# A change to a kernel

A Trainium2 kernel in raw Bass. Each change is traced through the code before it is run; then its result is given, and at the end why.

## The inputs

From the reference program:

~~~python
kernel_name = 'mk_prb_d1_jaxref_r8_e9d5bd'
_drawn_inputs = setup_inputs
def setup_inputs(seed: int=0):
    np.random.seed(seed)
    _w = jnp.asarray
    def _L0_attn_setup():
        import jax, jax.numpy as jnp
        import numpy as np
        EMB, KDIM, B, S = (128, 64, 8, 256)
        key = jax.random.key(seed)
        kx, kq, kk, kv1, kv2 = jax.random.split(key, 5)
        def xavier(k, shape):
            fan_in, fan_out = shape
            lim = (6.0 / (fan_in + fan_out)) ** 0.5
            return jax.random.uniform(k, shape, jnp.float32, -lim, lim)
        return {'x': jax.random.normal(kx, (B, S, EMB), jnp.float32), 'w_q': xavier(kq, (EMB, KDIM)), 'w_k': xavier(kk, (EMB, KDIM)), 'w_v1': xavier(kv1, (EMB, KDIM)), 'w_v2': xavier(kv2, (KDIM, EMB))}
    _L0_attn_in = _L0_attn_setup()
    def _L0_ffn_setup():
        import jax, jax.numpy as jnp
        import numpy as np
        E = 16
        H = 128
        F = 256
        TOP_K = 1
        B, S = (2, 128)
        key = jax.random.key(seed)
        ks = jax.random.split(key, 7)
        s = 0.02
        return {'hidden_states': jax.random.normal(ks[0], (B, S, H), jnp.float32), 'w_router': jax.random.normal(ks[1], (E, H), jnp.float32) * s, 'gate_up_proj': jax.random.normal(ks[2], (E, H, 2 * F), jnp.float32) * s, 'down_proj': jax.random.normal(ks[3], (E, F, H), jnp.float32) * s, 'w_gate': jax.random.normal(ks[4], (F, H), jnp.float32) * s, 'w_up': jax.random.normal(ks[5], (F, H), jnp.float32) * s, 'w_down': jax.random.normal(ks[6], (H, F), jnp.float32) * s}
    _L0_ffn_in = _L0_ffn_setup()
    _d = {'L0_attn_x': _L0_attn_in['x'], 'L0_attn_w_q': _L0_attn_in['w_q'], 'L0_attn_w_k': _L0_attn_in['w_k'], 'L0_attn_w_v1': _L0_attn_in['w_v1'], 'L0_attn_w_v2': _L0_attn_in['w_v2'], 'L0_ffn_w_router': _L0_ffn_in['w_router'], 'L0_ffn_gate_up_proj': _L0_ffn_in['gate_up_proj'], 'L0_ffn_down_proj': _L0_ffn_in['down_proj'], 'L0_ffn_w_gate': _L0_ffn_in['w_gate'], 'L0_ffn_w_up': _L0_ffn_in['w_up'], 'L0_ffn_w_down': _L0_ffn_in['w_down']}
    _x0 = _d['L0_attn_x']
    _d['L0_attn_x'] = jax.random.normal(jax.random.fold_in(jax.random.key(seed), 1), (4, 1024, 128), dtype=_x0.dtype)
    del _x0
    return _d
def setup_inputs(seed=0):
    import zlib
    import numpy as np
    out = dict(_drawn_inputs(seed))
    spreads = {}
    factors = {'L0_ffn_w_router': 8.0,
     'L0_ffn_gate_up_proj': 8.0,
     'L0_ffn_down_proj': 8.0,
     'L0_ffn_w_gate': 6.961,
     'L0_ffn_w_up': 6.905,
     'L0_ffn_w_down': 6.879}
    for name, (base, spread) in spreads.items():
        noise = np.random.default_rng([zlib.crc32(name.encode()), seed]).standard_normal(out[name].shape)
        drawn = base * np.exp(spread * noise) if base else spread * noise
        out[name] = jnp.asarray(drawn.astype(out[name].dtype))
    for name, factor in factors.items():
        out[name] = (out[name] * factor).astype(out[name].dtype)
    return out
~~~

## The kernel

This version passes the check below. Parts that the changes do not touch are left out, as marked.

~~~python
from contextlib import ExitStack
import numpy as np
import concourse.bass as bass
import concourse.mybir as mybir
from concourse.alu_op_type import AluOpType as ALU
ACT = mybir.ActivationFunctionType
AX = mybir.AxisListType
F32 = mybir.dt.float32
F32R = mybir.dt.float32r
BF16 = mybir.dt.bfloat16
I32 = mybir.dt.int32
U32 = mybir.dt.uint32
U16 = mybir.dt.uint16
P = 128
GT = 4
GC = GT * P
# ... lines 17 to 19 left out
def build(nc, x, w_small, w_gate_up, w_down, scratch, y_rows, out):
    B, S, EMB = x.shape
    NT = B * S // P
    NG = NT // GT
    BT = S // P
    BG = BT // GT
    NE, FE = w_down.shape[1], w_down.shape[2]
    KD = 64
    FC = FE // P
# ... lines 29 to 44 stand in the diff
        top = [(nc.sbuf_base + 31) // 32 * 32]
        def size(shape, dt):
# ... lines 47 to 50 left out
        def sb(name, shape, dt=F32):
            t = nc.alloc_sbuf_tensor_at(name, shape, dt, offset=top[0])
            top[0] += size(shape, dt)
            return t
# ... lines 55 to 66 left out
        vr_all = sb("vr_all", [P, NT, VR])
        weh = sb("weh", [P, NE, 2 * FE], F32R)
        we_raw = nc.alloc_sbuf_tensor_at("we_raw", [P, NE, 2 * FE], F32, offset=top[0])
# ... lines 70 to 75 stand in the diff
        onesb = sb("onesb", [P, P], BF16)
        chosen = sb("chosen", [P, P], BF16)
        per_row = sb("per_row", [P, P], BF16)
        starts_b = sb("starts_b", [P, NE], BF16)
        lastf = sb("lastf", [P, NE])
# ... lines 81 to 84 left out
        total, mean, diff, sq, m2, both, var, rstd = [sb(f"ln{i}", [P, BT]) for i in range(8)]
        minus_half = sb("minus_half", [P, GT])
        table_use = sb("table_use", [P, 1])
        highest, score = sb("highest", [P, NT]), sb("score", [P, NT])
# ... lines 89 to 103 left out
        k_raw = sb("k_raw", [P, S])
        k_hi, k_lo = sb("k_hi", [P, S], F32R), sb("k_lo", [P, S], F32R)
# ... lines 106 to 113 stand in the diff
                           + [(f"sg{c}", [P, GC], F32) for c in range(FC)]
                           + [(f"h{c}", [P, GC], F32) for c in range(FC)]
                           + [("hot_eq", [P, BT, NE], F32), ("hot_sel", [P, BT, NE], F32),
                              ("hot_first", [P, BT], F32), ("xt", [P, GC], F32)])
        xth, xtl, sg, h = a[:XB], a[XB:2 * XB], a[2 * XB:2 * XB + FC], a[2 * XB + FC:2 * XB + 2 * FC]
        hot_eq, hot_sel, hot_first, xt = a[2 * XB + 2 * FC:]
        h_last = [nc.alloc_sbuf_tensor_at(f"h_last{c}", [P, GC], F32, offset=at)
# ... lines 121 to 128 stand in the diff
                           + [(f"esg{q}", [P, 2, FE], F32) for q in range(2)]
                           + [(f"eh{q}", [P, 2, FE], F32) for q in range(2)]
                           + [(f"eht{q}", [P, 2, FC, P], F32) for q in range(2)])
# ... lines 132 to 137 left out
        big = [psum(f"big{n}", 2 * GC) for n in range(2)]
        mid = [psum(f"mid{n}", GC) for n in range(2)]
        acc = [psum(f"acc{n}", GC) for n in range(2)]
        def sem(name, n=None):
            if n is None:
                return ctx.enter_context(nc.semaphore(name))
            return [ctx.enter_context(nc.semaphore(f"{name}{i}")) for i in range(n)]
        x_group_loaded = sem("x_group_loaded", 2)
        x_loaded, we_loaded, wed_loaded = sem("x_loaded", B), sem("we_loaded", B), sem("wed_loaded")
        ws_loaded = sem("ws_loaded")
# ... lines 148 to 154 stand in the diff
        xth_ready, xtl_ready = sem("xth_ready", 2), sem("xtl_ready", 2)
        vr_done, vr_kept = sem("vr_done", 2), sem("vr_kept", 2)
        qk_done, qk_kept = sem("qk_done", 2), sem("qk_kept", 2)
        gu_done, sg_ready, h_ready = sem("gu_done", 2), sem("sg_ready", 2), sem("h_ready", 2)
        ffn_done, shared_added = sem("ffn_done"), sem("shared_added", 2)
        top_ready, tanh_ready, score_ready = sem("top_ready"), sem("tanh_ready"), sem("score_ready")
        hot_step, onehot_ready = sem("hot_step"), sem("onehot_ready")
        weh_ready, wel_ready = sem("weh_ready"), sem("wel_ready")
        tiles_summed, ranked, ranks_used = sem("tiles_summed"), sem("ranked"), sem("ranks_used")
        starts_step, table_step, counted = sem("starts_step"), sem("table_step"), sem("counted")
        slots_ready, experts_ready = sem("slots_ready"), sem("experts_ready")
        row_sent = sem("row_sent", FLY)
        raw_ready, q_hi_ready, q_lo_ready = sem("raw_ready"), sem("q_hi_ready"), sem("q_lo_ready")
        k_hi_ready, k_lo_ready, k_hi_pieces = sem("k_hi_ready"), sem("k_lo_ready"), sem("k_hi_pieces")
        s_done, max_ready, exp_done = sem("s_done"), sem("max_ready"), sem("exp_done")
        pt_done, pt_ready, pv_done = sem("pt_done"), sem("pt_ready"), sem("pv_done")
        rden_ready, att_added, out_written = sem("rden_ready"), sem("att_added", 2), sem("out_written")
        last_added = sem("last_added")
        xe_loaded, ids_kept, scores_kept = sem("xe_loaded", 2), sem("ids_kept"), sem("scores_kept")
        xet_done, xeh_ready, xel_ready = sem("xet_done"), sem("xeh_ready"), sem("xel_ready")
        egu_done, esg_ready, eh_ready = sem("egu_done"), sem("esg_ready"), sem("eh_ready")
        eht_done, eht_ready = sem("eht_done"), sem("eht_ready")
        ey_done, y_ready, y_sent = sem("ey_done"), sem("y_ready"), sem("y_sent", NY)
        y_back, y_summed, last_summed = sem("y_back", 2 * B), sem("y_summed"), sem("last_summed")
# ... lines 179 to 183 left out
        block = ctx.enter_context(nc.Block())
        def score_block(i):
# ... lines 186 to 193 stand in the diff
        def spread(ap, n):
            return ap[:, :, None].to_broadcast([ap.shape[0], ap.shape[1], n])
# ... lines 196 to 226 left out
        def _(sp):
# ... lines 228 to 235 left out
            sp.dma_start(ws_raw[:, :], w_small).then_inc(ws_loaded, 16)
            def load_weights(b):
                e = slice(b * EB, (b + 1) * EB)
# ... lines 239 to 244 stand in the diff
                load_weights(b)
            def load_raw(col):
                for half in range(2):
                    at_half = slice(half * KD, (half + 1) * KD)
                    sp.dma_start(q_raw[at_half, :], qk_all[0:KD, bass.ds(col, S)]).then_inc(raw_ready, 16)
                    sp.dma_start(k_raw[at_half, :], qk_all[KD:P, bass.ds(col, S)]
                                 ).then_inc(raw_ready, 16)
            def store(t):
                sp.dma_start(out_tiles[:, bass.ds(t, GT), :], res[:, bass.ds(t, GT), :]).then_inc(out_written, 16)
# ... lines 254 to 260 left out
            sp.dma_start(wed[:, :, :], w_down).then_inc(wed_loaded, 16)
# ... lines 262 to 270 left out
            sp.wait_ge(experts_ready, 1)
# ... lines 272 to 312 left out
        def _(pool):
# ... lines 314 to 358 left out
            def weights_lo(t):
                pool.wait_ge(weh_ready, ON_DVE + ((t + 1) * LOW_PIECE - 1) // (2 * FE) + 1)
                cols = slice(t * LOW_PIECE, (t + 1) * LOW_PIECE)
                experts = slice(ON_DVE, NE)
# ... lines 363 to 399 left out
            def last_keys_lo(first, stop, n):
                pool.wait_ge(k_hi_pieces, n)
                last = pool.tensor_tensor(k_lo[:, first:stop], k_raw[:, first:stop],
# ... lines 403 to 439 left out
        def _(dve):
# ... lines 441 to 451 left out
            def statistics_2(b, u=None):
                t, n0 = ln_tiles(b, u)
                dve.wait_ge(ln_step, n0 + (BT if u is None else GT))
                dve.tensor_tensor(total[:, t], mean_e[:, t], mean_o[:, t], ALU.add).then_inc(ln_step, 1)
                dve.tensor_tensor(diff[:, t], mean_e[:, t], mean_o[:, t], ALU.subtract).then_inc(ln_step, 1)
                dve.tensor_tensor(m2[:, t], m2_e[:, t], m2_o[:, t], ALU.add).then_inc(ln_step, 1)
            def statistics_3(b, u=None):
                t, n0 = ln_tiles(b, u)
                dve.wait_ge(ln_step, n0 + (BT if u is None else GT) + 3)
# ... lines 461 to 464 left out
            def statistics_4(b, u=None):
                t, n0 = ln_tiles(b, u)
                dve.wait_ge(ln_step, n0 + (BT if u is None else GT) + 5)
                dve.scalar_tensor_tensor(out=both[:, t], in0=sq[:, t], scalar=P / 4, in1=m2[:, t], op0=ALU.mult,
                                         op1=ALU.add).then_inc(ln_step, 1)
            def statistics_5(b, u=None):
                t, n0 = ln_tiles(b, u)
                dve.wait_ge(ln_step, n0 + (BT if u is None else GT) + 6)
                dve.tensor_scalar(var[:, t], both[:, t], 1.0 / P, EPS, ALU.mult, ALU.add).then_inc(var_ready, 1)
            def normalize(g):
# ... lines 475 to 477 left out
                for t in range(GT):
                    dve.tensor_scalar(flat(rows[:, bass.ds(t0 + t, 1), 0:P]), flat(res[:, bass.ds(t0 + t, 1), :]),
                                      mean[:, u * GT + t:u * GT + t + 1], rstd[:, u * GT + t:u * GT + t + 1],
                                      ALU.subtract, ALU.mult).then_inc(xn_ready[u], 1)
# ... lines 482 to 486 left out
            def hidden(g, c):
# ... lines 488 to 490 left out
                dve.tensor_tensor((h if g < NG - 1 else h_last)[c][:, :], sg[c][:, :], big[c][:, GC:2 * GC], ALU.mult).then_inc(h_ready[c], 1)
            def add_shared(g):
                b, u = g // 2, g % 2
                dve.wait_ge(ffn_done, FIRST + g + 1)
                r = flat(res[:, bass.ds(g * GT, GT), :])
# ... lines 496 to 503 stand in the diff
                t = bass.ds((2 * b + u) * GT, GT)
                dve.wait_ge(tanh_ready, 2 * b + u + 1)
                dve.tensor_scalar(rows[:, t, SCORE], score[:, t], 0.5, 0.5, ALU.mult, ALU.add).then_inc(score_ready, 1)
            def choose(b, part):
                t = bass.ds(b * BT, BT)
# ... lines 509 to 515 stand in the diff
                    dve.tensor_tensor(sel, eq, repeat(lastf[:, :], BT), ALU.mult).then_inc(hot_step, 1)
                if part == 2:
                    dve.wait_ge(hot_step, 3 * b + 2)
                    dve.tensor_reduce(first, sel, AX.X, ALU.max).then_inc(hot_step, 1)
                if part == 3:
                    dve.wait_ge(hot_step, 3 * b + 3)
                    dve.tensor_tensor(onehot[:, :, t].rearrange("p e t -> p t e"), sel, spread(first, NE),
                                      ALU.is_equal).then_inc(onehot_ready, 1)
# ... lines 524 to 530 left out
            statistics(0, range(GT, BT))
            for part in (statistics_2, statistics_3, statistics_4, statistics_5):
# ... lines 533 to 539 stand in the diff
            dve.wait_ge(x_loaded[1], 16)
            statistics(1, range(BT))
# ... lines 542 to 593 left out
            def split_q_lo(b, half):
                cols = slice(half * S // 2, (half + 1) * S // 2)
# ... lines 596 to 599 left out
            def split_k(b, half):
                cols = slice(half * S // 2, (half + 1) * S // 2)
# ... lines 602 to 629 left out
            def name_experts():
# ... lines 631 to 642 left out
                dve.scalar_tensor_tensor(out=step_experts[:, :], in0=pair_code[:, 0:NP + 2],
                                         scalar=float(1 << 2 * CODE), in1=pair_code[:, 2:NP + 4], op0=ALU.mult,
                                         op1=ALU.add).then_inc(experts_ready, 1)
# ... lines 646 to 671 left out
            def row_max(b, i):
                dve.wait_ge(s_done, FIRST + b * BT + i + 1)
                buf, at = score_block(i)
                dve.tensor_reduce(negmax[:, i:i + 1], buf[:, at:at + (i + 1) * P], AX.X, ALU.max,
                                  negate=True).then_inc(max_ready, 1)
# ... lines 677 to 681 left out
            def add_returned(g):
                tiles = slice(g * GT, (g + 1) * GT)
                if g < BG * (B - 1):
                    dve.wait_ge(att_added[g % BG], FIRST + g // BG + 1)
# ... lines 686 to 703 stand in the diff
                        in1=r, op0=ALU.mult, op1=ALU.add)
                    if last_half:
                        last.then_inc(last_added, 1)
                if not last_half:
                    last.then_inc(att_added[g], 1)
            def first_half(b, first):
                if first:
                    for i in range(BT - 2):
                        row_max(b, i)
                        if i == 1:
                            add_shared(NG - 3)
                        if i == GT:
# ... lines 716 to 724 stand in the diff
                if not first:
# ... lines 726 to 731 left out
            def second_half(b, following):
                if b == B - 1:
                    for g in DVE_ORDER[:BG]:
                        add_returned(g)
                if b == B - 2 and following is not None:
                    for i in range(GT, BT - 1):
                        row_max(following, i)
                    return
                sums(b)
                if following is None:
                    add_attention(b, 0)
                    if b == B - 1:
                        for g in DVE_ORDER[BG:-1]:
                            add_returned(g)
                    return
                split_k(following, 0)
                split_q_lo(following, 0)
                add_attention(b, 0)
                row_max(following, 0)
                split_q_lo(following, 1)
                row_max(following, 1)
                split_k(following, 1)
                for i in range(2, BT - 2):
                    row_max(following, i)
                    if i < BT - 3:
                        weights_lo(3 * b + i + 2)
# ... lines 758 to 769 left out
            def expert_hidden(p, q, m):
                dve.wait_ge(esg_ready, p + 1)
                n = used(p)
                for v in range(n):
                    last = dve.scalar_tensor_tensor(out=eh[q][:, v, :], in0=esg[q][:, v, :],
# ... lines 775 to 777 left out
                last.then_inc(eh_ready, 1)
# ... lines 779 to 791 left out
            def rows_lo(p, q):
                dve.wait_ge(xeh_ready, p + 1)
                n = used(p)
                dve.tensor_tensor(flat(xel[q][:, 0:n, :]), rows_at(p)[:, 0:n * P],
                                  flat(xeh[q][:, 0:n, :]).bitcast(F32), ALU.subtract).then_inc(xel_ready, 1)
# ... lines 797 to 809 left out
        def _(act):
            def keep_xt(g):
# ... lines 812 to 816 left out
                act.copy(xt[:, :], acc[u][:, :]).then_inc(xt_kept[u], 1)
# ... lines 818 to 820 left out
                act.copy(xth[g % XB][:, :], xt[:, :]).then_inc(xth_ready[u], 1)
# ... lines 822 to 830 stand in the diff
                act.copy(qk_all[:, g * GC:(g + 1) * GC], mid[1][:, :]).then_inc(qk_kept[u], 1)
            def gate(g, c):
                act.wait_ge(gu_done[c], g + 1)
                act.wait_ge(h_ready[c], FIRST + g)
                act.activation(sg[c][:, :], big[c][:, 0:GC], ACT.Silu).then_inc(sg_ready[c], 1)
            def score_tanh(g):
                t = slice(g * GT, (g + 1) * GT)
                act.wait_ge(top_ready, g + 1)
                act.activation(score[:, t], highest[:, t], ACT.Tanh, scale=0.5).then_inc(tanh_ready, 1)
            def weights_hi(e):
                act.wait_ge(we_loaded[e // EB], 16)
                act.copy(flat(weh[:, e:e + 1, :]), flat(we_raw[:, e:e + 1, :])).then_inc(weh_ready, 1)
# ... lines 843 to 854 left out
            def split_q_hi(b, half):
                cols = slice(half * S // 2, (half + 1) * S // 2)
                act.wait_ge(raw_ready, 64 * b + 64)
                act.wait_ge(s_done, FIRST + b * BT)
                act.mul(q_hl[:, cols], q_raw[:, cols], float(KD) ** -0.5).then_inc(q_hi_ready, 1)
            def load_table(function):
                act.activation(table_use[:, :], minus_half[:, 0:1], function)
# ... lines 862 to 870 stand in the diff
            keep_qk(0)
# ... lines 872 to 899 left out
            def exp(b, i):
                act.wait_ge(max_ready, b * BT + i + 1)
                if not (isinstance(b, int) and b == 0):
                    act.wait_ge(pt_done, FIRST + (b - 1) * STEPS + (i if i < GT else GT + i) + 1)
                act.wait_ge(rden_ready, FIRST + b)
                buf, at = score_block(i)
                act.activation(prob[i][:, 0:(i + 1) * P], buf[:, at:at + (i + 1) * P], ACT.Exp,
                               bias=negmax[:, i:i + 1], accum_out=den[:, i:i + 1]).then_inc(exp_done, 1)
            def rows_hi(p, q):
                act.wait_ge(xet_done, p + 1)
                n = used(p)
                act.copy(flat(xeh[q][:, 0:n, :]), rows_at(p)[:, 0:n * P]).then_inc(xeh_ready, 1)
# ... lines 912 to 919 stand in the diff
                        exp(b, i)
                    for n in range(GT):
                        keep_pt(b, n)
                        if n < GT - 1:
                            exp(b, GT + n + 1)
                elif b == B - 1:
                    keep_pt(b, 0)
                    keep_pt(b, 1)
                    exp(b, BT - 1)
                    keep_pt(b, 2)
# ... lines 930 to 940 stand in the diff
                    for n in range(GT + 1, LATER + 1):
                        keep_pt(b, n)
                    rows_hi(0, 0)
                    rows_hi(1, 1)
                    return
                if b == B - 2:
                    for n in range(LATER + 2, STEPS):
# ... lines 948 to 961 stand in the diff
                if p == 5:
                    split_q_hi(B - 1, 1)
            phase_c(first_half, second_half)
            load_table(ACT.Silu)
            def expert_gate(p, q, m, loop):
# ... lines 967 to 970 left out
                for v in range(n):
                    last = act.activation(esg[q][:, v, :], big[q][:, v * GC:v * GC + FE], ACT.Silu,
                                          scale=slot_score[:, m, v:v + 1])
                last.then_inc(esg_ready, 1)
            def keep_rows(p, q, sent, r=None):
# ... lines 976 to 981 left out
                act.copy(flat(y[r][:, 0:n, :]), acc[0][:, 0:n * P]).then_inc(y_ready, 1)
# ... lines 983 to 1008 left out
        def _(pe):
# ... lines 1010 to 1014 left out
            def small(a0, a1):
                return wsh[:, a0 - QK0:a1 - QK0], wsl[:, a0 - QK0:a1 - QK0]
            def warm_up(n):
                for _ in range(n):
# ... lines 1019 to 1026 stand in the diff
                    pe.wait_ge(xn_ready[u], b * GT + t + 1)
                    last = pe.transpose(acc[u][:, t * P:(t + 1) * P], rows[:, g * GT + t, 0:P], identf[:, :])
                last.then_inc(xt_done[u], 1)
# ... lines 1030 to 1038 stand in the diff
                b, u = g // 2, g % 2
                pe.wait_ge(xtl_ready[u], b + 1)
                pe.wait_ge(qk_kept[1 - u], FIRST + b + u)
                product(mid[1][:, :], small(QK0, QK0 + P), (xth[g % XB][:, :], xtl[g % XB][:, :])
                        ).then_inc(qk_done[u], 1)
            def gate_up(g, c, between=None):
                pe.wait_ge(h_ready[c], FIRST + g)
                for n, w0 in enumerate((GATE0, UP0)):
                    last = product(big[c][:, n * GC:(n + 1) * GC], small(w0 + c * P, w0 + (c + 1) * P),
                                   (xth[g % XB][:, :], xtl[g % XB][:, :]))
                    if between and n == 0:
                        between()
# ... lines 1051 to 1059 stand in the diff
                for t in range(GT):
                    for c in range(FC):
                        cols = slice(t * P, (t + 1) * P)
                        last = pe.matmul(acc[u][:, cols], (h if g < NG - 1 else h_last)[c][:, cols],
                                         ws_raw[:, DOWN0 + c * P:DOWN0 + (c + 1) * P], start=c == 0,
                                         stop=c == FC - 1)
                    if between and t == GT // 2 - 1:
# ... lines 1067 to 1079 stand in the diff
            project_qk(0)
            gate_up(0, 0)
# ... lines 1082 to 1093 left out
            def count():
                pe.wait_ge(const_made, CONSTS)
                pe.wait_ge(tiles_summed, 2)
                pe.wait_ge(qk_kept[1], FIRST + B)
                pe.matmul(mid[1][:, 0:NE], onesb[:, :], upto_tile[:, :, NT - 1], start=True, stop=True
# ... lines 1099 to 1105 stand in the diff
                pe.matmul(mid[0][:, :], per_row[:, :], spread(starts_b[:, :], NT), start=False, stop=True
                          ).then_inc(ranked, 1)
# ... lines 1108 to 1122 left out
            def experts(p, q):
                if q == 0:
                    word[0] = pe.value_load(words[0:1, bass.ds(p // 2, 1)])
                e = [pe.snap((word[0] >> (4 * q + n) * CODE) & (NE - 1)) for n in range(4)]
                return e[:2], e[2:]
            ahead = []
            def transpose_rows(p, q):
# ... lines 1130 to 1132 left out
                for v in range(used(p)):
                    last = pe.transpose(rows_at(p)[:, v * P:(v + 1) * P], xe[q][:, v, 0:P], identf[:, :])
                last.then_inc(xet_done, 1)
            def scores(b, i):
                if i % GT == 0:
                    pe.wait_ge(q_lo_ready, 2 * b + i // GT + 1)
                    pe.wait_ge(k_lo_ready, FIRST + 2 * b + i // GT + 1)
                if b == 0 and i < GT:
                    pe.wait_ge(h_ready[i // 2], FIRST + NG)
                if b == B - 1 and i < GT:
                    pe.wait_ge(eh_ready, NP - 1 + i // 2)
                pe.wait_ge(exp_done, FIRST + b * BT + (-1, -1, 0, 0, 2, 4, 5, 6)[i] if b or i > 1 else FIRST)
                buf, at = score_block(i)
                q = q_hl[:, i * P:(i + 1) * P]
                for k0 in range(0, (i + 1) * P, GC):
                    k1 = min(k0 + GC, (i + 1) * P)
                    dst = buf[:, at + k0:at + k1]
                    pe.matmul(dst, q, k_hi[:, k0:k1], start=True, stop=False)
                    if k1 == (i + 1) * P:
                        pe.matmul(buf[:, at + i * P:at + k1], identb[:, :], causal[:, :], start=False, stop=False)
                    last = pe.matmul(dst, q, k_lo[:, k0:k1], start=False, stop=True)
                last.then_inc(s_done, 1)
            def transposes(b, n):
                kb, c0 = block_of(n)
                g = 0 if n < GT else 1
                pe.wait_ge(pt_ready, FIRST + b * STEPS + max(n - 1, 0))
                if b == B - 2 and n == LATER + 1:
                    pe.wait_ge(xel_ready, NP)
                if b == B - 2 and n == LATER + 2:
                    pe.wait_ge(eht_ready, NP)
                for r in range(c0 // P, GT):
                    pe.wait_ge(exp_done, FIRST + b * BT + g * GT + r + 1)
                    last = pe.transpose(mid[n % 2][:, r * P:(r + 1) * P],
                                        prob[g * GT + r][:, kb * P:(kb + 1) * P], identf[:, :])
                last.then_inc(pt_done, 1)
            def weigh(b, n):
                kb, c0 = block_of(n)
                g = 0 if n < GT else 1
                if kb == 0:
                    pe.wait_ge(att_added[g], FIRST + b)
                    if b == 0:
                        pe.wait_ge(shared_added[g], FIRST + B)
# ... lines 1175 to 1239 stand in the diff
                    pe.wait_ge(xel_ready, p + 1)
                    pe.wait_ge(eh_ready, p - 1 if loop else max(p - 1, 0))
                w = [flat(m[:, bass.ds(e[v], 1), :]) for m in (weh, wel)]
                product(big[q][:, v * GC:(v + 1) * GC], (xeh[q][:, v, :], xel[q][:, v, :]), w
                        ).then_inc(egu_done, 1)
            def transpose_hidden(p, q):
                pe.wait_ge(eh_ready, p + 1)
                pe.wait_ge(eht_ready, p)
                for v in range(used(p)):
                    for c in range(FC):
                        n = v * FC + c
                        last = pe.transpose(mid[1][:, n * P:(n + 1) * P], eh[q][:, v, c * P:(c + 1) * P],
                                            identf[:, :])
                last.then_inc(eht_done, 1)
            def down(p, q, e):
# ... lines 1255 to 1258 left out
                for v in range(used(p)):
                    for c in range(FC):
                        last = pe.matmul(acc[0][:, v * P:(v + 1) * P], eht[q][:, v, c, :],
                                         flat(wed[:, bass.ds(e[v], 1), c * P:(c + 1) * P]), start=c == 0,
                                         stop=c == FC - 1)
                last.then_inc(ey_done, 1)
            def step(p, q):
                e, e_before = ahead.pop()
                if live(p, False):
                    for v in range(used(p)):
                        gate_up(p, q, v, e, False)
# ... lines 1270 to 1275 stand in the diff
                if live(p - 1, False):
                    transpose_hidden(p - 1, 1 - q)
# ... lines 1278 to 1293 left out
            phase_e(first_half, second_half)
CONSTS = 14
LOW_PIECE = 64
# ... lines 1297 to 1302 stand in the diff
ROUND = float(1 << 30)
CODE = 4
# ... lines 1305 to 1310 left out
LATER = 7
FLY = 4
FIRST = 1
def block_of(n):
    kb = n if n < GT else n - GT
    return kb, (kb if n < GT else max(kb - GT, 0)) * P
def kernel(L0_attn_x, L0_attn_w_q, L0_attn_w_k, L0_attn_w_v1, L0_attn_w_v2, L0_ffn_w_router,
           L0_ffn_gate_up_proj, L0_ffn_down_proj, L0_ffn_w_gate, L0_ffn_w_up, L0_ffn_w_down):
    import concourse.bacc as bacc
    from concourse.bass_utils import run_bass_kernel_spmd
    x = np.ascontiguousarray(L0_attn_x)
# ... lines 1322 to 1331 stand in the diff
    slot_tiles = n_tokens // P + E
    nc = bacc.Bacc("TRN2", target_bir_lowering=False, num_devices=1)
    arrays = {"x": x, "w_small": w_small, "w_gate_up": np.ascontiguousarray(gate_up),
              "w_down": np.ascontiguousarray(down)}
# ... lines 1336 to 1341 left out
~~~

## The check

Each version is built for the chip and then run in the instruction-level simulator with its race detector on. The run must end, and the outputs must be finite and agree with the reference within bounds. A version can fail by a data race, a semaphore race, a deadlock, NaN or inf, wrong values, a read of memory that it has not written, or a refusal by the build. The simulator fills memory that was never written with NaN and refuses most reads of bytes that still belong to an earlier tile.

## Change 1, to the kernel above

~~~diff
--- before.py
+++ after.py
@@ -29,16 +29,16 @@
     NS = scratch.shape[0] // P
     NP = NS // 2
     ID, SCORE, ROW = P, P + 1, P + 2
-    VR = P + NE
+    VR = KD + NE
     EB = NE // B
     assert (S - K_FIRST) % K_PIECE == 0
     assert (NE - ON_DVE) * 2 * FE == NT * LOW_PIECE and NP % 6 == 0 and NE == 1 << CODE and EMB == P and BG == 2 and FC == 2 and w_gate_up.shape[2] == GC
-    V10, QK0 = 0, VR
+    QK0 = VR
     GATE0 = QK0 + 2 * KD
     UP0 = GATE0 + FE
-    DOWN0 = UP0 + FE
-    V20 = DOWN0 + FC * P
-    WS = V20 + P
+    V20 = UP0 + FE
+    DOWN0 = V20 + P
+    WS = DOWN0 + FC * P
     assert w_small.shape[1] == WS
     STEPS = GT + 2 * GT
     with ExitStack() as ctx:
@@ -70,6 +70,7 @@
         wel = sb("wel", [P, NE, 2 * FE], F32R)
         wed = sb("wed", [P, NE, FE])
         identf = sb("identf", [P, P])
+        wv2 = sb("wv2", [P, P])
         identb = sb("identb", [P, P], BF16)
         causal = sb("causal", [P, P], BF16)
         before = sb("before", [P, P], BF16)
@@ -106,8 +107,8 @@
         negmax, den, rden = sb("negmax", [P, BT]), sb("den", [P, BT]), sb("rden", [P, BT])
         att_start = top[0]
         ws_raw = sb("ws_raw", [P, WS])
-        wsh = sb("wsh", [P, DOWN0 - QK0], F32R)
-        wsl = sb("wsl", [P, DOWN0 - QK0], F32R)
+        wsh = sb("wsh", [P, V20 - QK0], F32R)
+        wsl = sb("wsl", [P, V20 - QK0], F32R)
         xth_at = top[0]
         a, a_end = overlay(top[0], [(f"xth{n}", [P, GC], F32R) for n in range(XB)]
                            + [(f"xtl{n}", [P, GC], F32R) for n in range(XB)]
@@ -121,8 +122,9 @@
                   for c, at in enumerate((xth_at + (NG - 3) % XB * size([P, GC], F32),
                                           xth_at + (XB + (NG - 3) % XB) * size([P, GC], F32)))]
         c, c_end = overlay(att_start, [(f"prob{i}", [P, (i + 1) * P], F32) for i in PROB_ORDER]
-                           + [(f"pt{n}", [P, GC], F32) for n in range(2)])
-        prob, pt = [c[PROB_ORDER.index(i)] for i in range(BT)], c[BT:]
+                           + [(f"pt{n}", [P, GC], F32) for n in range(PTS)]
+                           + [(f"mixed{g}", [P, GC], F32) for g in range(BG)])
+        prob, pt, mixed = [c[PROB_ORDER.index(i)] for i in range(BT)], c[BT:BT + PTS], c[BT + PTS:]
         (rt_over,), b_end = overlay(c_end, [("rt_over", [1, NS, NE], F32)])
         d, d_end = overlay(rows_start, [(f"xeh{q}", [P, 2, P], F32R) for q in range(2)]
                            + [(f"xel{q}", [P, 2, P], F32R) for q in range(2)]
@@ -148,7 +150,9 @@
         blanked, scratch_blank = sem("blanked"), sem("scratch_blank")
         const_made, const_step = sem("const_made"), sem("const_step")
         ws_split, ws_hi = sem("ws_split"), sem("ws_hi")
-        v12_done, v12_kept = sem("v12_done"), sem("v12_kept")
+        wv2_loaded = sem("wv2_loaded")
+        mixed_kept, mixed_out = sem("mixed_kept", 2), sem("mixed_out", 2)
+        last_kept, last_out = sem("last_kept"), sem("last_out")
         ln_step, var_ready, rstd_ready = sem("ln_step"), sem("var_ready"), sem("rstd_ready")
         xn_ready, xt_done = sem("xn_ready", 2), sem("xt_done", 2)
         xt_kept = sem("xt_kept", 2)
@@ -186,8 +190,8 @@
             at = (i % 2) * GC if i < GT else 0
             return big[i // 2 if i < GT else i % 2], at
         def weighed(b, g, r):
-            if isinstance(b, int) and b == B - 1 and g == 1 and r > 0:
-                return big[(r - 1) // 2][:, (r - 1) % 2 * GC:(r - 1) % 2 * GC + P]
+            if b == B - 1 and g == 1:
+                return big[r // 2][:, r % 2 * GC:r % 2 * GC + P]
             return acc[g][:, r * P:(r + 1) * P]
         def flat(ap):
             return ap.rearrange("p a b -> p (a b)")
@@ -239,6 +243,7 @@
                 sp.dma_start(we_raw[:, e, :], w_gate_up[:, e, :]).then_inc(we_loaded[b], 16)
             sp.wait_ge(x_group_loaded[1], 16)
             load_x(1)
+            sp.dma_start(wv2[:, :], w_small[:, V20:V20 + P]).then_inc(wv2_loaded, 16)
             for b in range(B - 1):
                 if b < B - 2:
                     load_x(b + 2)
@@ -496,8 +501,8 @@
                 dve.tensor_tensor(r, acc[u][:, :], r, ALU.add).then_inc(shared_added[u], 1)
             def top_logit(g):
                 b, u = g // 2, g % 2
-                dve.wait_ge(vr_kept[u], FIRST + 2 * b + 2)
-                dve.tensor_reduce(highest[:, bass.ds(g * GT, GT)], vr_all[:, bass.ds(g * GT, GT), P:VR], AX.X,
+                dve.wait_ge(vr_kept[u], FIRST + b + 1)
+                dve.tensor_reduce(highest[:, bass.ds(g * GT, GT)], vr_all[:, bass.ds(g * GT, GT), KD:VR], AX.X,
                                   ALU.max).then_inc(top_ready, 1)
             def to_score(g):
                 b, u = g // 2, g % 2
@@ -509,7 +514,7 @@
                 eq, sel, first = hot_eq[:, :, :], hot_sel[:, :, :], hot_first[:, :]
                 if part == 0:
                     dve.wait_ge(top_ready, 2 * b + 2)
-                    dve.tensor_tensor(eq, vr_all[:, t, P:VR], spread(highest[:, t], NE), ALU.is_equal
+                    dve.tensor_tensor(eq, vr_all[:, t, KD:VR], spread(highest[:, t], NE), ALU.is_equal
                                       ).then_inc(hot_step, 1)
                 if part == 1:
                     dve.wait_ge(hot_step, 3 * b + 1)
@@ -533,7 +538,7 @@
                 part(0, 1)
             normalize(0)
             dve.wait_ge(ws_hi, 1)
-            dve.tensor_tensor(wsl[:, :], ws_raw[:, QK0:DOWN0], wsh[:, :].bitcast(F32), ALU.subtract
+            dve.tensor_tensor(wsl[:, :], ws_raw[:, QK0:V20], wsh[:, :].bitcast(F32), ALU.subtract
                               ).then_inc(ws_split, 1)
             normalize(1)
             xt_lo(0)
@@ -686,18 +691,21 @@
                 dve.wait_ge(y_back[g], 16)
                 dve.tensor_tensor(flat(res[:, tiles, :]), flat(res[:, tiles, :]), flat(expert_out[:, tiles, :]),
                                   ALU.add).then_inc(last_summed, 1)
+            def keep_mixed(b, g):
+                dve.wait_ge(pv_done, FIRST + b * STEPS + (STEPS if g else GT))
+                dve.tensor_copy(mixed[g][:, :], acc[g][:, :]).then_inc(mixed_kept[g], 1)
             def add_attention(b, g):
                 if b == B - 1:
                     dve.wait_ge(last_summed, DVE_ORDER.index(b * BG + g) + 1)
-                last_half = isinstance(b, int) and b == B - 1 and g == 1
+                last_half = b == B - 1 and g == 1
                 dve.wait_ge(rden_ready, FIRST + b + 1)
                 if not last_half:
-                    dve.wait_ge(pv_done, FIRST + b * STEPS + (STEPS if g else GT))
+                    dve.wait_ge(mixed_out[g], b + 1)
                 for t in range(GT):
                     if last_half and t == 1:
                         add_returned(DVE_ORDER[-1])
                     if last_half:
-                        dve.wait_ge(pv_done, FIRST + b * STEPS + 2 * GT + t + 1)
+                        dve.wait_ge(last_out, t + 1)
                     r = flat(res[:, bass.ds(b * BT + g * GT + t, 1), :])
                     last = dve.scalar_tensor_tensor(
                         out=r, in0=weighed(b, g, t), scalar=rden[:, g * GT + t:g * GT + t + 1],
@@ -716,9 +724,11 @@
                             add_shared(NG - 2)
                         if i == GT + 1:
                             add_shared(NG - 1)
+                if not first:
+                    keep_mixed(b - 1, 1)
                 if b == B - 1:
+                    row_max(b, BT - 1)
                     add_attention(b - 1, 1)
-                    row_max(b, BT - 1)
                     return
                 row_max(b, BT - 2)
                 row_max(b, BT - 1)
@@ -822,9 +832,7 @@
             def keep_logits(g):
                 b, u = g // 2, g % 2
                 act.wait_ge(vr_done[u], b + 1)
-                act.copy(vr_all[:, g * GT:g * GT + GT - 1, :],
-                         mid[0][:, 0:(GT - 1) * VR].rearrange("p (t n) -> p t n", n=VR)).then_inc(vr_kept[u], 1)
-                act.copy(flat(vr_all[:, g * GT + GT - 1:(g + 1) * GT, :]), acc[u][:, 0:VR]).then_inc(vr_kept[u], 1)
+                act.copy(flat(vr_all[:, g * GT:(g + 1) * GT, :]), mid[0][:, 0:GT * VR]).then_inc(vr_kept[u], 1)
             def keep_qk(g):
                 b, u = g // 2, g % 2
                 act.wait_ge(qk_done[u], b + 1)
@@ -862,9 +870,7 @@
             act.wait_ge(const_made, 1)
             load_table(ACT.Silu)
             act.wait_ge(ws_loaded, 16)
-            act.copy(wsh[:, :], ws_raw[:, QK0:DOWN0]).then_inc(ws_hi, 1)
-            act.wait_ge(v12_done, 1)
-            act.copy(ws_raw[:, V10:V10 + P], mid[1][:, 0:P]).then_inc(v12_kept, 1)
+            act.copy(wsh[:, :], ws_raw[:, QK0:V20]).then_inc(ws_hi, 1)
             keep_xt(0)
             keep_logits(0)
             keep_xt(1)
@@ -912,8 +918,15 @@
             def keep_pt(b, n):
                 _, c0 = block_of(n)
                 act.wait_ge(pt_done, FIRST + b * STEPS + n + 1)
-                act.wait_ge(pv_done, FIRST + b * STEPS + max(n - 1, 0))
-                act.copy(pt[n % 2][:, c0:GC], mid[n % 2][:, c0:GC]).then_inc(pt_ready, 1)
+                act.wait_ge(pv_done, FIRST + b * STEPS + n + 1 - PTS if b or n >= PTS else FIRST)
+                act.copy(pt[n % PTS][:, c0:GC], mid[n % 2][:, c0:GC]).then_inc(pt_ready, 1)
+            def keep_mixed(b, g):
+                act.wait_ge(pv_done, FIRST + b * STEPS + (STEPS if g else GT))
+                act.copy(mixed[g][:, :], acc[g][:, :]).then_inc(mixed_kept[g], 1)
+            def keep_last(part):
+                act.wait_ge(pv_done, FIRST + B * STEPS)
+                cols = slice(part * GC // 2, (part + 1) * GC // 2)
+                act.copy(mixed[1][:, cols], acc[1][:, cols]).then_inc(last_kept, 1)
             def first_half(b, first):
                 if first:
                     for i in range(GT + 1):
@@ -930,11 +943,12 @@
                     keep_pt(b, 3)
                 else:
                     keep_pt(b, 0)
+                    keep_pt(b, 1)
                     exp(b, BT - 2)
-                    keep_pt(b, 1)
                     keep_pt(b, 2)
+                    keep_pt(b, 3)
                     exp(b, BT - 1)
-                    keep_pt(b, 3)
+                keep_mixed(b, 0)
                 keep_pt(b, GT)
             def second_half(b, following):
                 if b == B - 2 and following is None:
@@ -948,14 +962,27 @@
                         keep_pt(b, n)
                         exp(following, GT + n - LATER - 2)
                     return
-                if following is not None:
-                    split_q_hi(following, 0)
-                for n in range(GT + 1, STEPS):
-                    keep_pt(b, n)
-                    if following is not None and n > GT + 1:
-                        exp(following, n - GT - 2)
-                    if following is not None and n == GT + 2:
-                        split_q_hi(following, 1)
+                if following is None:
+                    for n in range(GT + 1, STEPS):
+                        keep_pt(b, n)
+                    for part in range(2):
+                        keep_last(part)
+                    return
+                keep_pt(b, GT + 1)
+                split_q_hi(following, 0)
+                split_q_hi(following, 1)
+                keep_pt(b, GT + 2)
+                keep_pt(b, GT + 3)
+                exp(following, 0)
+                exp(following, 1)
+                keep_pt(b, 2 * GT)
+                exp(following, 2)
+                keep_pt(b, 2 * GT + 1)
+                exp(following, 3)
+                keep_pt(b, 2 * GT + 2)
+                keep_pt(b, 2 * GT + 3)
+                exp(following, GT)
+                exp(following, GT + 1)
             def between(p):
                 if p == 3:
                     split_q_hi(B - 1, 0)
@@ -1019,8 +1046,6 @@
                     pe.transpose(mid[0][:, 0:P], identf[:, :], identf[:, :])
             def transpose_x(g):
                 b, u = g // 2, g % 2
-                if b == 1:
-                    pe.wait_ge(vr_kept[u], FIRST + 2)
                 if b > 1:
                     pe.wait_ge(shared_added[u], FIRST + b - 1)
                 for t in range(GT):
@@ -1030,9 +1055,9 @@
             def project_logits(g):
                 b, u = g // 2, g % 2
                 pe.wait_ge(xt_kept[u], b + 1)
-                pe.wait_ge(vr_kept[1 - u], FIRST + 2 * (b + u))
+                pe.wait_ge(vr_kept[1 - u], FIRST + b + u)
                 for t in range(GT):
-                    dst = mid[0][:, t * VR:(t + 1) * VR] if t < GT - 1 else acc[u][:, 0:VR]
+                    dst = mid[0][:, t * VR:(t + 1) * VR]
                     last = pe.matmul(dst, xt[:, t * P:(t + 1) * P], ws_raw[:, 0:VR], start=True, stop=True)
                 last.then_inc(vr_done[u], 1)
             def project_qk(g):
@@ -1051,9 +1076,7 @@
                 last.then_inc(gu_done[c], 1)
             def down(g, between=None):
                 b, u = g // 2, g % 2
-                if g + 2 < NG:
-                    pe.wait_ge(vr_kept[u], FIRST + 2 * b + 4)
-                else:
+                if g + 2 >= NG:
                     pe.wait_ge(shared_added[u], FIRST + b)
                 for c in range(FC):
                     pe.wait_ge(h_ready[c], FIRST + g + 1)
@@ -1067,13 +1090,10 @@
                         between()
                 last.then_inc(ffn_done, 1)
             pe.wait_ge(const_made, 2)
-            warm_up(18)
-            pe.wait_ge(ws_loaded, 16)
-            pe.matmul(mid[1][:, 0:P], ws_raw[0:KD, V10:V10 + P], ws_raw[0:KD, V20:V20 + P], start=True, stop=True
-                      ).then_inc(v12_done, 1)
+            warm_up(20)
             transpose_x(0)
             warm_up(6)
-            pe.wait_ge(v12_kept, 1)
+            pe.wait_ge(ws_loaded, 16)
             project_logits(0)
             transpose_x(1)
             pe.wait_ge(ws_split, 1)
@@ -1099,7 +1119,7 @@
                           ).then_inc(counted, 1)
             def rank():
                 pe.wait_ge(starts_step, 4)
-                pe.wait_ge(vr_kept[1], FIRST + 2 * B)
+                pe.wait_ge(vr_kept[1], FIRST + B)
                 pe.matmul(mid[0][:, :], before[:, :], flat(onehot[:, :, :]), start=True, stop=False)
                 pe.matmul(mid[0][:, :], onesb[:, :], flat(upto_tile[:, :, :]), start=False, stop=False)
                 pe.matmul(mid[0][:, :], chosen[:, :], flat(onehot[:, :, :]), start=False, stop=False)
@@ -1175,65 +1195,103 @@
                     if b == B - 1:
                         pe.wait_ge(y_ready, NP)
                 pe.wait_ge(pt_ready, FIRST + b * STEPS + n + 1)
-                v = flat(vr_all[:, bass.ds(b * BT + kb, 1), 0:P])
-                for r in range(c0 // P, GT):
-                    cols = slice(r * P, (r + 1) * P)
-                    own_bank = isinstance(b, int) and b == B - 1 and g == 1
-                    last = pe.matmul(weighed(b, g, r), pt[n % 2][:, cols], v, start=kb == 0 and (r == 0 or own_bank),
-                                     stop=True, skip_group_check=True)
-                last.then_inc(pv_done, 1)
+                half = kb % 2 * KD
+                pe.matmul(acc[g][half:half + KD, c0:GC], flat(vr_all[:, b * BT + kb:b * BT + kb + 1, 0:KD]),
+                          pt[n % PTS][:, c0:GC], start=kb < 2, stop=True, skip_group_check=True
+                          ).then_inc(pv_done, 1)
+            def to_output(b, g, r):
+                keys = KD if g == 0 and r == 0 else P
+                return pe.matmul(weighed(b, g, r), mixed[g][0:keys, r * P:(r + 1) * P], wv2[0:keys, :], start=True,
+                                 stop=True, skip_group_check=True)
+            def outputs(b, g):
+                if b == 0 and g == 0:
+                    pe.wait_ge(wv2_loaded, 16)
+                pe.wait_ge(mixed_kept[g], b + 1)
+                for r in range(GT):
+                    last = to_output(b, g, r)
+                last.then_inc(mixed_out[g], 1)
+            def last_output(r):
+                pe.wait_ge(last_kept, r // 2 + 1)
+                to_output(B - 1, 1, r).then_inc(last_out, 1)
             def first_half(b, first):
-                if b == 0:
+                if first:
                     down(NG - 2)
                     for i in range(GT + 1):
                         scores(b, i)
                     down(NG - 1, lambda: scores(b, GT + 1))
                     pe.wait_ge(ranks_used, 1)
-                if b == B - 1:
                     transposes(b, 0)
-                    for n in range(GT):
-                        transposes(b, n + 1)
+                    scores(b, GT + 2)
+                    transposes(b, 1)
+                    scores(b, BT - 1)
+                else:
+                    transposes(b, 0)
+                    transposes(b, 1)
+                    if b < B - 1:
+                        scores(b, BT - 1)
+                    else:
+                        outputs(b - 1, 1)
+                transposes(b, 2)
+                transposes(b, 3)
+                for n in range(GT):
+                    weigh(b, n)
+                if not first and b < B - 1:
+                    outputs(b - 1, 1)
+            def second_half(b, following):
+                if b == B - 2 and following is not None:
+                    scores(following, GT)
+                    transposes(b, LATER + 2)
+                    scores(following, GT + 1)
+                    transposes(b, LATER + 3)
+                    transposes(b, LATER + 4)
+                    scores(following, GT + 2)
+                    for n in range(LATER + 1, STEPS):
                         weigh(b, n)
+                    scores(following, BT - 1)
                     return
-                transposes(b, 0)
-                if not first:
-                    scores(b, BT - 1)
-                if first:
-                    scores(b, GT + 2)
-                for n in range(GT):
-                    transposes(b, n + 1)
-                    if first and n == 0:
-                        scores(b, GT + 3)
-                    weigh(b, n)
-            def second_half(b, following):
-                if b == B - 2 and following is None:
-                    for n in range(GT, LATER):
-                        transposes(b, n + 1)
-                        if n == LATER - 1:
-                            pe.wait_ge(experts_ready, 1)
-                            ahead.append(experts(0, 0))
-                        weigh(b, n)
+                transposes(b, GT)
+                transposes(b, GT + 1)
+                outputs(b, 0)
+                transposes(b, GT + 2)
+                transposes(b, GT + 3)
+                if b == B - 2:
+                    pe.wait_ge(experts_ready, 1)
+                    ahead.append(experts(0, 0))
                     transpose_rows(0, 0)
+                    weigh(b, GT)
+                    weigh(b, GT + 1)
+                    pe.wait_ge(pt_ready, FIRST + b * STEPS + GT + 3)
                     transpose_rows(1, 1)
                     return
-                if b == B - 2:
-                    for n in range(LATER, STEPS):
-                        if LATER < n < STEPS - 1:
-                            transposes(b, n + 1)
-                        if n > LATER:
-                            weigh(b, n)
-                        if n < LATER + 3:
-                            scores(following, GT + n - LATER)
-                    scores(following, BT - 1)
+                if following is None:
+                    weigh(b, GT)
+                    weigh(b, GT + 1)
+                    transposes(b, GT + 4)
+                    transposes(b, GT + 5)
+                    weigh(b, GT + 2)
+                    weigh(b, GT + 3)
+                    transposes(b, GT + 6)
+                    transposes(b, GT + 7)
+                    for n in range(2 * GT, STEPS):
+                        weigh(b, n)
+                    for r in range(GT):
+                        last_output(r)
                     return
-                for n in range(GT, STEPS):
-                    if n + 1 < STEPS:
-                        transposes(b, n + 1)
-                    if following is not None and n > GT + 1:
-                        scores(following, n - GT - 1)
+                scores(following, 0)
+                for n in range(GT, 2 * GT):
                     weigh(b, n)
-                    if following is not None and n == GT + 1:
-                        scores(following, 0)
+                scores(following, 1)
+                scores(following, 2)
+                transposes(b, 2 * GT)
+                transposes(b, 2 * GT + 1)
+                scores(following, 3)
+                scores(following, GT)
+                transposes(b, 2 * GT + 2)
+                transposes(b, 2 * GT + 3)
+                for n in range(2 * GT, STEPS):
+                    weigh(b, n)
+                scores(following, GT + 1)
+                scores(following, GT + 2)
             phase_c(first_half, second_half)
             def gate_up(p, q, v, e, loop):
                 if v == 0:
@@ -1270,6 +1328,7 @@
                 if p + 1 < NP + 2:
                     ahead.append(experts(p + 1, 1 - q))
                 if p == NP - 1:
+                    weigh(B - 2, LATER - 1)
                     weigh(B - 2, LATER)
                 if live(p - 2, False):
                     down(p - 2, q, e_before)
@@ -1297,6 +1356,7 @@
 ON_DVE = 12
 LAST_STORES = ((0, GT - 1), (GT - 1, GT))
 HIGH_FROM = (0, 3, 6, 9, 10)
+PTS = 4
 PROB_ORDER = (0, 1, 2, 7, 3, 4, 5, 6)
 XB = 3
 CHOSEN = float(1 << 20)
@@ -1322,10 +1382,10 @@
     F = L0_ffn_w_down.shape[1]
     E = L0_ffn_down_proj.shape[0]
     w_down = np.transpose(L0_ffn_w_down).reshape(F // P, P, P).transpose(1, 0, 2).reshape(P, F)
-    w_v1t, w_v2 = (np.concatenate([w, w], axis=0) for w in (np.transpose(L0_attn_w_v1), L0_attn_w_v2))
+    w_v2 = np.concatenate([L0_attn_w_v2, L0_attn_w_v2], axis=0)
     w_small = np.ascontiguousarray(np.concatenate([
-        w_v1t, np.transpose(L0_ffn_w_router), L0_attn_w_q, L0_attn_w_k, np.transpose(L0_ffn_w_gate),
-        np.transpose(L0_ffn_w_up), w_down, w_v2], axis=1))
+        L0_attn_w_v1, np.transpose(L0_ffn_w_router), L0_attn_w_q, L0_attn_w_k, np.transpose(L0_ffn_w_gate),
+        np.transpose(L0_ffn_w_up), w_v2, w_down], axis=1))
     gate_up = np.transpose(L0_ffn_gate_up_proj, (1, 0, 2))
     down = np.reshape(L0_ffn_down_proj, (E, F // P, P, P)).transpose(2, 0, 1, 3).reshape(P, E, F)
     n_tokens = x.shape[0] * x.shape[1]
~~~

### Trace

1. Hunks. B=4, S=1024, NT=32, NG=8, BT=8, KD=64, NE=16, FE=256, FC=2, STEPS=12, FIRST=1.
- VR 144→80; `V20`, `DOWN0` swap: QK0=80, GATE0=208, UP0=464, V20=720, DOWN0=848, WS=1104.
- New `wv2` [P,P]; `wsh`/`wsl` stay 640 wide.
- Overlay c: four `pt`, two `mixed`.
- New semaphores `wv2_loaded`, `mixed_kept`, `mixed_out`, `last_kept`, `last_out`; `v12_*` removed.
- `weighed`: last half into `big[r // 2]`.
- SP loads `wv2`.
- `vr_kept` counts once per group; logits at `KD:VR`.
- DVE `keep_mixed`; `add_attention` waits on `mixed_out`/`last_out`; `row_max(b, BT-1)` moved up.
- ACT: one logits copy, `keep_pt` over four slots, `keep_mixed`, `keep_last`, new order.
- PE: acc waits on `vr_kept` dropped, `weigh` transposed, `outputs`, new order, extra `weigh(B-2, LATER-1)`.
- PTS=4; host layout.

2. Layout. The host gives w_v1 (64), router (16), q, k (128), gate, up (512), w_v2 doubled (128), w_down (256) = 1104 = WS. `wv2` is loaded from column 720 and awaited in `outputs(0,0)`. `GT*VR` = 320 ≤ 512 fits `mid[0]`.

3. `vr_kept`. `keep_logits(g)` raises `vr_kept[u]` to FIRST+b+1, the value `top_logit` waits for. `project_logits(g)` waits `vr_kept[1-u] ≥ FIRST+b+u`: g=1 needs 2 (keep 0), g=2 needs `vr_kept[1]` 2 (keep 1). `rank` needs 5 after four copies. Counts agree.

4. Dropped waits: who now orders PE writes to `acc[u]` after `keep_xt` reads? `transpose_x(2)` overwrites `acc[0]` read by `keep_xt(0)`; `project_logits(0)` waited `xt_kept[0] ≥ 1` and is issued before `transpose_x(1)`. `transpose_x(3)` needs `project_logits(1)` earlier; `down(g)` needs `keep_xt(g+2)` finished, met if `project_logits(g+2)` or `project_qk(g+2)` precedes it on PE. That loop (lines 1082–1093) is left out. The deleted wait stood for `keep_logits(g+2)`, which itself needs `project_logits(g+2)` issued before `down(g)`, and that waits `xt_kept[u]`. The same argument covers `transpose_x` at b=1: `vr_kept[u] ≥ FIRST+2` needed `project_logits(u)` earlier. Closed.

5. `weigh` arithmetic. Even kb goes to partitions 0–63, odd to 64–127, `start=kb < 2`. The Trainium skill, "PSUM — Partial Sum Buffer", says a first matmul clears bits per bank and written quadrants, so the halves are independent. g=0: kb=0 writes columns 0:512, kb=1 128:512, kb=2 adds 256:512, kb=3 adds 384:512. Upper columns 0:128 are not written by this group; `to_output` uses `keys = KD` there. `keep_mixed` copies them anyway; `transpose_x`/`down` wrote the whole bank earlier, so they are finite. g=1: kb 0 and 1 both cover 0:512. The doubled `wv2` sums the halves. `to_output` with `start=True` overwrites its columns and leaves the others' data.

6. `acc[g]` chain. weigh → `pv_done` → `keep_mixed` (5 for b=0,g=0; 13 for g=1) → `mixed_kept` → `outputs` → `mixed_out` → `add_attention` → `att_added` → next weigh at kb=0. `mixed[g]` is rewritten only after the next batch's weighs, behind `att_added`. `mixed_kept[0]` is ACT only; `mixed_kept[1]` DVE only, three times for `outputs(0..2,1)`. `keep_last` waits 49, the final count. `last_output` writes `big[r//2]`, four separate banks; its last reader `exp(3,7)` precedes `keep_last` on ACT, and `transposes` waited `exp_done`.

7. `pt` slots. `keep_pt(n)` waits `pv_done ≥ FIRST+12b+n-3`, i.e. weigh n−4 done; 12 % 4 = 0 keeps slots aligned. Weigh order stays 0..11 per batch; for b=2: 4, 5, then 6, 7 in `step`, then 8..11.

8. Deadlock, b=0. PE first half: T0, s6, T1, s7, T2, T3, W0–3. s7 needs exp 5; ACT's `first` list issues exp5 after keep0, which needs only T0. exp6, exp7 follow their scores; DVE `row_max(0,6),(0,7)` come first. ACT `keep_mixed(0,0)` needs W3, then `keep_pt(4)` needs T4, which waits `pt_ready ≥ 4`. Second half: T4, T5, outputs, T6, T7, then s(1,0), which needs `split_q_lo`/`split_k` on DVE, ahead of `add_attention(0,0)`, and `split_q_hi` after keep5. keep6, keep7 need W2, W3. exp(1,0) waits pt_done for T0. keep8 needs T8, after s1, s2; s(1,2) needs exp(1,0), issued before keep8. s(1,1) needs the half-0 split only. s3 needs exp0; s4 needs exp2, issued after keep8, T8 precedes s3. keep9 needs T9; T10 needs keep8, T11 keep9. exp(1,3) needs T7. W8–11 need keep8–11; exp3 needs s3 and `row_max`. s5 needs exp4, which waits T(0,8) and follows keep11; s6 needs exp5, needing `row_max(1,5)` after s5. All proceed.

9. b=1, 2 first half. PE: T0, T1, s7 (needs exp6), T2. ACT: keep0, keep1, exp6. DVE: `keep_mixed(b-1,1)`, `row_max` 6, 7, then the left-out `if not first:` block. `outputs(b-1,1)` is issued after W0–3; W0 needs `att_added[0]`. If DVE waits on `mixed_out[1]` after both row_max, exp7 is still reachable, and `keep_mixed(b,0)` waits only on W3. T4 needs exp 4..7; `sums(b)` follows. W4 needs `att_added[1]`, free after outputs. No cycle.

10. b=2 second half, first call. PE: T4, T5, outputs, T6, T7, `transpose_rows(0,0)`, W4, W5, wait `pt_ready ≥ 32`, `transpose_rows(1,1)`. 1+24+4+3 = 32 means 31 increments, through keep6. T6 is in `mid[0]`, T7 in `mid[1]`. Does `rows_at` alias a bank still being read? Its body is left out. The wait covers keep6 (`mid[0]`), consistent with `rows_at(1)` in `mid[0]`; formerly `weigh(b,6)` gave the same wait before both calls. Now `transpose_rows(0,0)` comes before it, covered only through keep5 (T7's wait). If `rows_at(0)` sat in `mid[0]`, both pairs would share a bank and the left-out waits would have to order them; ACT runs `rows_hi(0,0)` and `rows_hi(1,1)` after keep7. In `acc[0]`, it would collide with `outputs(2,0)` unless lines 1130–1132 wait; before the change `acc[0]` likewise held results awaiting `add_attention`. These lines do not decide it.

11. b=3. PE: T0, T1, `outputs(2,1)`, needing DVE `keep_mixed(2,1)` on W(2,11), already issued with s(3,7) after. DVE then `row_max(3,7)`, `add_attention(2,1)`. ACT exp7 between keep1 and keep2 needs only that row_max. `outputs(3,0)` writes `acc[0]` after W0 waited `y_ready`. Last half: T8 needs keep6, keep8 needs W4; order holds.

12. Same-engine neighbours. DVE `keep_mixed` writes `mixed[1]`, read by PE only. `keep_last` parts write disjoint columns of `mixed[1]` while PE writes `big`, not `acc[1]`. `mixed[1]` prior reader `outputs(2,1)` is covered through `att_added[1]` and `pv_done`.

13. Space. `vr_all` shrinks 8 KiB, `ws_raw` 256 B; `wv2` +0.5 KiB; overlay c grows 8 KiB from 22 to 30 KiB. The weights region from `att_start` is 9.3 KiB plus the a overlay of about 23 KiB; `rt_over` starts at `c_end`, now at 30 KiB, nearer the end of a. `prob` 18 KiB, `pt` to 26 KiB, `mixed` to 30 KiB. `pt[2]`, `pt[3]`, `mixed` alias phase-A buffers: `xtl2` ends 21.3, `sg` 21.3–25.3, `h` 25.3–29.3, `hot_*`, `xt`. Their first writes follow T2, issued after `down(NG-1)` and `ranks_used`; `down(7)` waited `h_ready`, and `h` readers are earlier matmuls. `h_last` lies lower, unchanged.

14. Weighing. No count mismatch, cycle or unordered access follows from the printed lines. The riskiest new access is `outputs` overwriting `acc[g]` under the copy, closed by `pe.wait_ge(mixed_kept[g], b + 1)`; next is the early `transpose_rows(0,0)`, resting on left-out lines. A pass is expected, with a race the likeliest failure.

Verdict before the run: it passes the check (chance of passing: 66 in 100).

### Result

The version passed the check. It also gave the right result on a Trainium2 chip.

## Why change 1 passed

A near version failed with a data race:

~~~text
PsumBankConflict: PSUM bank conflict (core 0): Activation READ(acc1) and the earlier PE WRITE(acc1) both use PSUM bank 7, partitions 0-31, and nothing orders them: the earlier instruction is PE instruction #1002 and engine Activation is only synchronized with PE instructions through #1000.
Prior Instruction I-5338 :  PE Matmult wait:S[pt_ready]>=48 out=[dt.float32@acc1_set+256:[[512, 64], [1, 256]]] in=[dt.float32@pt2_134_set+256:[[512, 128], [1, 256]], dt.float32@vr_all_53_set+2400:[[2560, 128], [1, 64]]] start_tensor_calc=False stop_tensor_calc=True tile_size=(128, 64) tile_position=(0, 0)  update:S[pv_done]++1
[cut]
~~~

From that version to this one:

~~~diff
--- before.py
+++ after.py
@@ -924,7 +924,7 @@
                 act.wait_ge(pv_done, FIRST + b * STEPS + (STEPS if g else GT))
                 act.copy(mixed[g][:, :], acc[g][:, :]).then_inc(mixed_kept[g], 1)
-            def keep_last(r):
-                act.wait_ge(pv_done, FIRST + (B - 1) * STEPS + 2 * GT + r + 1)
-                cols = slice(r * P, (r + 1) * P)
+            def keep_last(part):
+                act.wait_ge(pv_done, FIRST + B * STEPS)
+                cols = slice(part * GC // 2, (part + 1) * GC // 2)
                 act.copy(mixed[1][:, cols], acc[1][:, cols]).then_inc(last_kept, 1)
             def first_half(b, first):
@@ -966,6 +966,6 @@
                     for n in range(GT + 1, STEPS):
                         keep_pt(b, n)
-                    for r in range(GT):
-                        keep_last(r)
+                    for part in range(2):
+                        keep_last(part)
                     return
                 keep_pt(b, GT + 1)
@@ -1212,5 +1212,5 @@
                 last.then_inc(mixed_out[g], 1)
             def last_output(r):
-                pe.wait_ge(last_kept, r + 1)
+                pe.wait_ge(last_kept, r // 2 + 1)
                 to_output(B - 1, 1, r).then_inc(last_out, 1)
             def first_half(b, first):
~~~

The tightest place is `keep_last`, where ACT reads `acc[1]`, a single PSUM bank that every late `weigh` still writes. The Trainium skill, "PSUM — Partial Sum Buffer", states the deciding rule: two engines must not touch one bank and quadrant at once, even at different columns. `act.wait_ge(pv_done, FIRST + B * STEPS)` waits for 49, the count after the last `weigh`, so no write to `acc[1]` is left in flight.

The near version waited `FIRST + (B - 1) * STEPS + 2 * GT + r + 1`, that is 46 + r. This is enough for columns r·128 onward for one tile to be final, but later weighs still write the bank. The message's I-5338 waits `pt_ready>=48`, so it is `weigh(3, 10)`: kb=6, columns 256:512, partitions 0–63, `pt2`, `vr_all` offset 2400 = 30·80. The reader is not named; it is likely `keep_last(0)` (wait 46, columns 0:128), the first such read: with one PE instruction per `weigh`, #1000 is `weigh(3, 8)`, which brings `pv_done` to 46. The columns are disjoint but the bank is the same, so message and skill agree.

The kernel before the change used that same per-tile count in `add_attention`. It was safe there because `weighed` gave each r of the last half its own bank.

The trace in hindsight. Step 6 decided it ("`keep_last` waits 49, the final count"), though step 14 ranked `outputs` riskiest.

Step 8, false waits:
- "s(1,2) needs exp(1,0)" and "s3 needs exp0": both wait `exp_done` 9, met by exp(0,7).
- "s4 needs exp2": exp1.
- "s5 needs exp4": exp3.
- "s6 needs exp5": exp4.
- "exp(1,3) needs T7": T3.

Step 9, "s7 (needs exp6)": exp5. Each error overstated a wait, so the no-cycle finding survives. Step 11 understated one: exp(3,7) does not need "only that row_max", since `exp` also waits on `pt_done` for T(2,11), which PE issues before s(3,7), and on `rden_ready`.

Step 13 lists `xt` as aliased; without padding it starts at byte 31072, past the end of `mixed` at 30720.

Steps 4, 9, 10 and 13 rested on left-out lines. The pass, with the right result on the chip, settles the `transpose_rows(0, 0)` doubt for the schedules run.

To carry over. When a change moves per-tile accumulators into one PSUM bank, check that each ACT or DVE read of it waits for the last matmul into that bank and quadrant that PE issues before it waits for the read, not only the last one into its own columns.
